# A change to a kernel

A Trainium2 kernel in raw Bass. Each change is traced through the code before it is run; then its result is given, and at the end why.

## The inputs

From the reference program:

~~~python
kernel_name = 'mk_decoder_postln_d1_seqx_r4_299f48'
~~~

The reference program's inputs, by name, type and shape:

~~~text
x: float32 [8, 512, 256]
ctx_1024: float32 [8, 64, 256]
L0_attn_ln_g: float32 [256]
L0_attn_ln_b: float32 [256]
L0_attn_W_in: float32 [1024, 256]
L0_attn_conv_w: float32 [512, 4]
L0_attn_conv_b: float32 [512]
L0_attn_W_x: float32 [48, 512]
L0_attn_W_dt: float32 [512, 16]
L0_attn_dt_bias: float32 [512]
L0_attn_A_log: float32 [512, 16]
L0_attn_D: float32 [512]
L0_attn_W_out: float32 [256, 512]
L0_xattn_Wq: float32 [256, 256]
L0_xattn_Wk: float32 [256, 256]
L0_xattn_Wv: float32 [256, 256]
L0_xattn_gru_wih: float32 [768, 256]
L0_xattn_gru_whh: float32 [768, 256]
L0_xattn_gru_bih: float32 [768]
L0_xattn_gru_bhh: float32 [768]
L0_xattn_slot_norm_w: float32 [256]
L0_xattn_input_norm_w: float32 [256]
L0_ffn_W_fc: float32 [1024, 256]
L0_ffn_W_proj: float32 [256, 1024]
~~~

## The kernel

This version passes the check below. Parts that the changes do not touch are left out, as marked.

~~~python
from contextlib import ExitStack
import concourse.bass as bass
from concourse import mybir
F32 = mybir.dt.float32
BF16 = mybir.dt.bfloat16
ALU = mybir.AluOpType
ACT = mybir.ActivationFunctionType
AX = mybir.AxisListType
P = 128
BATCH, L, E = 8, 512, 256
DIN, NS, DTR, KC = 512, 16, 16, 4
M = 64
F = 4 * E
NI = 3
ET, DT, FT, TT = E // P, DIN // P, F // P, L // P
BC = 2 * NS
PAIRS = NS // 2
GROUPS = DT * PAIRS
LAG = 2
SCALE = float(E) ** -0.5
LN_EPS, RMS_EPS = 1e-5, 1e-6
BETA, THRESHOLD, STEPS = 0.9, 1.0, 5
HR = 3
COLS = {}
_at = 0
for _name, _n in (("conv_w", DT * KC), ("conv_b", DT), ("dt_bias", DT), ("A_log", DT * NS), ("D", DT),
                  ("bih", 6), ("bhh", 6), ("slot_w", ET), ("input_w", ET), ("ln_g", ET), ("ln_b", ET)):
    COLS[_name] = slice(_at, _at + _n)
# ... lines 29 to 35 stand in the diff
c_sq c_ve c_rs c_norm x_full pnT_ready g_ready vw_ready sq_ready lnss_done rsb_done sc_done mx_done nmx_done ex_done
rz_done an0_done lnv_done rt_done eps_done newton_done an_done trz_ready nh_ready v1_done v2_done n_ready d_done e_done h_done
xs_done x2_stat x2_aggr x2_ve x2_rs x2_norm x2T_ready
f_full f_relu f_sq fd_full y_copied spike out_res out_stat out_aggr out_ve out_rs out_norm
xin_load xres_load ctx_load out_store
""".split()
def decoder_layer(nc, x, ctx_in, cols_d, w_inT, w_xT, w_dtT, w_outT, wq_d, wk_d, wv_d, wihT, whhT, w_fcT, w_prT, out):
    with ExitStack() as ctx:
        def sb(name, shape, dt=F32):
            return ctx.enter_context(nc.sbuf_tensor(name, shape, dt))
        def ps(name, shape):
            return ctx.enter_context(nc.psum_tensor(name, shape, F32))
        w_in = sb("w_in", [P, ET, 2 * DIN])
# ... lines 49 to 61 left out
        ident = sb("ident", [P, P])
        ones = sb("ones", [P, M])
        mhalf = sb("mhalf", [P, TT])
        rms_eps = sb("rms_eps", [P, 1])
        sel32 = sb("sel32", [3 * BC, BC])
        sel = sb("sel", [3 * BC, BC], BF16)
        reg_a = sb("reg_a", [P, 2060 + HR * 1024])
# ... lines 69 to 75 stand in the diff
        bcr = reg_a[0:3 * BC, 0:L]
        dtin = reg_a[3 * BC:3 * BC + DTR, L:2 * L]
        xn = reg_y[:, 0:2, :].rearrange("p a (b e) -> p (a b) e", e=E)
        xnT = reg_y[:, 2:4, :]
        sp = reg_y
        yv = reg_y
        xin = sb("xin", [P, TT, E])
        xres = sb("xres", [P, TT, E])
        u2 = sb("u2", [P, DT, L])
        sz = sb("sz", [P, DT, L])
        dt = sb("dt", [P, DT, L])
        dtu = sb("dtu", [P, DT, L])
# ... lines 88 to 90 left out
        hT = sb("hT", [P, ET, L])
        x2 = sb("x2", [P, TT, E])
# ... lines 93 to 98 left out
        sc = sb("sc", [M, L])
        an = sb("an", [M, L])
        rt = sb("rt", [M, L])
        gT = sb("gT", [P, ET, M])
        pnT = sb("pnT", [P, ET, M])
        vw = sb("vw", [M, 3 * E])
# ... lines 105 to 111 stand in the diff
        px = ps("px", [P, 2, L])
        s = {n: ctx.enter_context(nc.semaphore(n)) for n in COUNTS}
        late_weights_in = ctx.enter_context(nc.semaphore("late_weights_in"))
        weights_in = ctx.enter_context(nc.semaphore("weights_in"))
        consts_done = ctx.enter_context(nc.semaphore("consts_done"))
        params_done = ctx.enter_context(nc.semaphore("params_done"))
        setup_full = ctx.enter_context(nc.semaphore("setup_full"))
        setup_copied = ctx.enter_context(nc.semaphore("setup_copied"))
# ... lines 120 to 123 left out
        def col(name, j):
            return cols[:, COLS[name].start + j:COLS[name].start + j + 1]
# ... lines 126 to 146 left out
            body(BATCH + 1, False, False, True)
        SLOTS = GROUPS + LAG + 1
        SPIKE_OPS = 2 + 3 * (STEPS - 1)
        plan = {}
# ... lines 151 to 177 stand in the diff
                    slot_step(*step)
        def chunk_end(g):
            c, r = divmod(g - LAG, PAIRS)
            return c - 1 if 1 <= c <= DT and r == 0 else None
        @block.sync
        def _(sp_):
            for dst, src in loads:
                sp_.dma_start(dst[:], src).then_inc(weights_in, 16)
            for dst, src in late_loads:
                sp_.dma_start(dst[:], src).then_inc(late_weights_in, 16)
            sp_.wait_ge(weights_in, 16 * len(loads))
            sp_.wait_ge(arrived, 4)
            sp_.sem_clear(range(s[COUNTS[0]].num, s[COUNTS[-1]].num + 1))
            sp_.sem_clear(arrived)
            sp_.sem_inc(go, 1)
            def body(i, mamba, slots, ffn):
# ... lines 194 to 200 stand in the diff
                    sp_.wait_ge(s["out_norm"], TT)
                    sp_.dma_start(tokens(out, i - 2), acc.rearrange("p (i e) -> p i e", e=E)).then_inc(s["out_store"], 16)
                    waits += ["out_store"]
                if mamba:
                    if slots:
                        sp_.wait_ge(s["pnT_ready"], 2)
                    sp_.dma_start(ctxt[:], ctx_in[bass.ds(i, 1)].rearrange("a m e -> (a m) e")).then_inc(s["ctx_load"], 16)
# ... lines 208 to 216 left out
        def _(pool):
            pool.memset(ones[:], 1.0).then_inc(consts_done, 1)
            pool.memset(mhalf[:], -0.5).then_inc(consts_done, 1)
            pool.memset(rms_eps[:], RMS_EPS).then_inc(consts_done, 1)
            pool.memset(ident[:], 0.0).then_inc(consts_done, 1)
            pool.wait_ge(consts_done, 4)
            pool.affine_select(out=ident[:], in_=ident[:], compare_op=ALU.not_equal, fill=1.0, base=0,
                               pattern=[[-1, P]], channel_multiplier=1).then_inc(consts_done, 1)
# ... lines 225 to 231 stand in the diff
                    pool.wait_ge(s["c_ve"], 1)
                    pool.tensor_tensor(small[:, 2:3], small[:, 1:2], mhalf[0:M, 0:1], ALU.pow).then_inc(s["c_rs"], 1)
                elif step == "cand":
                    pool.wait_ge(s["n_ready"], ET * (k + 1))
                    pool.tensor_tensor(nh, hT[:].rearrange("p a t -> p (a t)"), nn, ALU.subtract).then_inc(s["d_done"], 1)
                elif (step, k) == ("final", 1):
                    rstd("x2")
# ... lines 239 to 262 stand in the diff
                        q = g % PAIRS
                        pool.wait_ge(s["scan_done"], g + 1)
                        pool.wait_ge(s["cb_ready"], 2 * q + 2)
                        pool.tensor_tensor(h[:, g % HR], h[:, g % HR], cb[:, 2 * q:2 * q + 2], ALU.mult).then_inc(s["hc_done"], 1)
                    if mamba and chunk_end(g) is not None:
                        c = chunk_end(g)
                        pool.wait_ge(s["ypost_done"], c + 1)
                        pool.tensor_tensor(yv[:, c], yv[:, c], sz[:, c], ALU.mult).then_inc(s["yz_done"], 1)
# ... lines 271 to 276 left out
        def _(pe):
            def merge_weights():
                pe.wait_ge(late_weights_in, 16 * len(late_loads))
                for e1 in range(ET):
                    for d in range(ET):
                        mm = pe.matmul(px[:, e1, 0:E], wk[:, d, e1 * P:(e1 + 1) * P], wq[:, d, :], start=(d == 0), stop=(d == ET - 1))
                mm.then_inc(setup_full, 1)
                for e1 in range(ET):
                    pe.wait_ge(setup_copied, e1 + 1)
                    for j in range(2):
                        for d in range(ET):
# ... lines 288 to 294 stand in the diff
                    if k == 1:
                        pe.wait_ge(s["c_norm"], 1)
                        for e in range(ET):
                            mm = pe.transpose(px[:, 0, e * M:(e + 1) * M], ctxt[:, e * P:(e + 1) * P], ident[0:M, 0:M])
                        mm.then_inc(s["x_full"], 1)
                    if k == 2:
                        pe.wait_ge(s["pnT_ready"], 2)
                        for e in range(ET):
                            for d in range(ET):
                                mm = pe.matmul(px[:, 1, e * M:(e + 1) * M], mqk[:, d, e * P:(e + 1) * P], pnT[:, d],
                                               start=(d == 0), stop=(d == ET - 1))
                        mm.then_inc(s["x_full"], 1)
                    if k == 3:
                        for j in range(2):
                            if j == 1:
                                pe.wait_ge(s["g_ready"], 2)
                            for d in range(ET):
                                mm = pe.matmul(px[0:M, j, 0:384], pnT[:, d], wvih[:, d, j * 384:(j + 1) * 384],
                                               start=(d == 0), stop=(d == ET - 1))
                            mm.then_inc(s["x_full"], 1)
                    return
                f0 = 4 + 10 * k
                if step == "norm":
                    pe.wait_ge(s["vw_ready"], 2)
                    if k:
                        pe.wait_ge(s["h_done"], k)
# ... lines 321 to 346 stand in the diff
                    for e in range(ET):
                        mm = pe.matmul(px[:, b, :], whh[:, e, (4 + j) * P:(5 + j) * P], hT[:, e], start=(e == 0), stop=(e == ET - 1))
                    mm.then_inc(s["x_full"], 1)
                elif step == "cand_x":
                    b = (j + 1) % 2
                    pe.wait_ge(s["nh_ready"], ET * k + j + 1)
                    pe.matmul(px[:, b, :], vw[:, (4 + j) * P:(5 + j) * P], an[:], start=True, stop=True).then_inc(s["x_full"], 1)
                elif step == "up":
                    ffn_up(k)
                elif step == "final":
                    if k == 0:
                        pe.wait_ge(s["h_done"], NI)
                        pe.wait_ge(s["v2_done"], 2 * NI)
                        for i2 in range(TT):
                            for e in range(ET):
                                o = (i2 % 2) * E + e * P
                                mm = pe.transpose(px[:, i2 // 2, o:o + P], hT[:, e, i2 * P:(i2 + 1) * P], ident[:])
                        mm.then_inc(s["x_full"], 1)
                    if k == 2:
                        pe.wait_ge(s["x2_norm"], TT)
                        for e in range(ET):
# ... lines 368 to 383 stand in the diff
                for c in range(DT):
                    mm = pe.matmul(pb[0:3 * BC + DTR, 2, :], w_x[:, c], u2[:, c], start=(c == 0), stop=(c == DT - 1))
                mm.then_inc(s["pre_full"], 1)
            def dt_proj():
# ... lines 388 to 392 left out
            def z_proj(c):
                if c >= 2:
                    pe.wait_ge(s["sz_ready"], c - 1)
                bank = py if c % 2 else pc
                for e in range(ET):
                    mm = pe.matmul(bank[:], w_in[:, e, (DT + c) * P:(DT + c + 1) * P], xnT[:, e], start=(e == 0), stop=(e == ET - 1))
                mm.then_inc(s["z_full"], 1)
            def ffn_up(f):
                if f < 2:
                    pe.wait_ge(s["x2T_ready"], 2)
                else:
                    pe.wait_ge(s["f_relu"], f - 1)
                for e in range(ET):
                    mm = pe.matmul(px[:, f % 2, :], w_fc[:, e, f * P:(f + 1) * P], x2T[:, e], start=(e == 0), stop=(e == ET - 1))
                mm.then_inc(s["f_full"], 1)
            def out_proj(c):
                for i2 in range(TT):
                    mm = pe.matmul(pb[:, i2, 0:E], yv[:, c, i2 * P:(i2 + 1) * P], w_out[:, c], start=(c == 0), stop=(c == DT - 1))
                    if c == DT - 1:
                        mm.then_inc(s["op_full"], 1)
            def ffn_down(i2):
                if i2 == 0:
                    pe.wait_ge(s["f_sq"], FT)
                for f in range(FT):
                    mm = pe.matmul(px[:, i2 // 2, (i2 % 2) * E:(i2 % 2 + 1) * E], hid[:, f, i2 * P:(i2 + 1) * P], w_pr[:, f],
                                   start=(f == 0), stop=(f == FT - 1))
                mm.then_inc(s["fd_full"], 1)
# ... lines 420 to 426 stand in the diff
                for j in range(2):
                    mm = pe.matmul(pb[:, 2 * (g % 2) + j, :], sel[:, n + j:n + j + 1].to_broadcast([3 * BC, P]), bcs[:], start=True, stop=True)
                mm.then_inc(s["bcb_full"], 1)
            def cbm(n):
                if n:
                    pe.wait_ge(s["cb_ready"], n)
                else:
                    pe.wait_ge(s["sz_ready"], DT)
                pe.matmul(pc[:], sel[:, NS + n:NS + n + 1].to_broadcast([3 * BC, P]), bcs[:], start=True, stop=True).then_inc(s["cb_full"], 1)
            def hsum(g):
# ... lines 437 to 440 left out
                for j in range(2):
                    for i2 in range(TT):
                        cols_ = slice(i2 * P, (i2 + 1) * P)
                        mm = pe.matmul(py[:, cols_], h[:, g % HR, j, cols_], ident[:], is_transpose=True,
                                       start=(q == 0 and j == 0 and i2 == 0), stop=(q == PAIRS - 1 and j == 1), skip_group_check=True)
                mm.then_inc(s["hsum_done"], 1)
            def y_back(c):
                pe.wait_ge(s["yt_ready"], c + 1)
                for i2 in range(TT):
                    mm = pe.transpose(pc[:, i2 * P:(i2 + 1) * P], yv[:, c, i2 * P:(i2 + 1) * P], ident[:])
                mm.then_inc(s["yback_full"], 1)
            def body(i, mamba, slots, ffn):
                def filler(position):
# ... lines 454 to 474 stand in the diff
                        if g == 0:
                            bcb(0)
                            cbm(0)
                            cbm(1)
                        if g + 1 < GROUPS:
# ... lines 480 to 513 stand in the diff
        def _(act):
            def merge_weights():
                act.wait_ge(setup_full, 1)
                act.activation(mqk[:], px[:, :, 0:E], ACT.Copy).then_inc(setup_copied, 1)
                for e1 in range(ET):
                    act.wait_ge(setup_full, 2 + e1)
# ... lines 520 to 525 stand in the diff
                    if k == 0:
                        act.activation(sc[:, 0:E], ctxt[:], ACT.Square, accum_out=small[:, 0:1]).then_inc(s["c_sq"], 1)
                    if k == 1:
                        act.wait_ge(s["x_full"], 1)
                        for e in range(ET):
                            act.activation(pnT[:, e], px[:, 0, e * M:(e + 1) * M], ACT.Copy, scale=col("input_w", e)).then_inc(s["pnT_ready"], 1)
                    if k == 2:
                        act.wait_ge(s["x_full"], 2)
# ... lines 534 to 541 left out
                if step == "norm":
                    if k:
                        act.wait_ge(s["h_done"], k)
                    act.activation(nn, hT[:].rearrange("p a t -> p (a t)"), ACT.Square).then_inc(s["sq_ready"], 1)
                    act.wait_ge(s["x_full"], f0 + 1)
                    act.activation(rt[:], px[M:2 * M, 0, :], ACT.Ln, scale=1.0 / E, bias=rms_eps[M:2 * M, :]).then_inc(s["lnss_done"], 1)
                    act.wait_ge(s["lnss_done"], k + 1)
                    act.activation(rt[:], rt[:], ACT.Exp, scale=-0.5).then_inc(s["rsb_done"], 1)
# ... lines 550 to 561 stand in the diff
                elif step == "cand_h":
                    act.wait_ge(s["x_full"], f0 + 7 + j)
                    act.activation(nh[:, j * L:(j + 1) * L], px[:, (j + 1) % 2, :], ACT.Identity, scale=0.5,
                                   bias=half_b[:, 4 + j:5 + j]).then_inc(s["nh_ready"], 1)
                elif step == "up":
                    act.wait_ge(s["f_full"], k + 1)
# ... lines 568 to 573 stand in the diff
                        act.activation(nn[:, j * L:(j + 1) * L], nh[:, j * L:(j + 1) * L], ACT.Tanh,
                                       bias=col("bih", 4 + j)).then_inc(s["n_ready"], 1)
                elif step == "final" and k == 3:
                    for e in range(ET):
                        act.wait_ge(s["x_full"], 4 + 10 * NI + 2 + e)
                        act.activation(x2T[:, e], px[:, e, :], ACT.Copy).then_inc(s["x2T_ready"], 1)
            def body(i, mamba, slots, ffn):
                def filler(position):
# ... lines 582 to 625 stand in the diff
                    act.activation(cb[:, n], pc[:], ACT.Copy).then_inc(s["cb_ready"], 1)
                def decay(g):
                    c, n = g // PAIRS, 2 * (g % PAIRS)
                    if g == 0:
                        act.wait_ge(s["da_zero"], 1)
                    if g % PAIRS == 0:
                        act.wait_ge(s["dt_ready"], c + 1)
# ... lines 633 to 637 left out
                for g in range(SLOTS):
                    if mamba:
# ... lines 640 to 648 left out
                        if g > LAG and (g - LAG) % PAIRS == PAIRS - 1:
                            c = (g - LAG) // PAIRS
                            act.wait_ge(s["hsum_done"], PAIRS * (c + 1))
                            act.wait_ge(s["dt_ready"], DT)
                            act.activation(yv[:, c], py[:], ACT.Copy).then_inc(s["yt_ready"], 1)
# ... lines 654 to 660 stand in the diff
                        act.wait_ge(s["post_full"], e + 1)
                        act.activation(hT[:, e], pb[:, e, :], ACT.Copy).then_inc(s["hT_loaded"], 1)
                meet(act, i + 2)
            iterations(act, body)
        @block.vector
        def _(dve):
# ... lines 667 to 687 left out
            def norm_stats(name, src):
                st, mv, var, _ = stats[name]
                for i2 in range(TT):
                    dve.bn_stats(st[:, i2], src[:, i2]).then_inc(s[f"{name}_stat"], 1)
                dve.wait_ge(s[f"{name}_stat"], TT)
                for i2 in range(TT):
                    dve.bn_aggr(mv[:, i2], st[:, i2]).then_inc(s[f"{name}_aggr"], 1)
                dve.wait_ge(s[f"{name}_aggr"], TT)
# ... lines 696 to 707 stand in the diff
                    spike(k)
                elif step == "out_stats":
                    dve.wait_ge(s["out_res"], 1)
                    norm_stats("out", memv)
                elif step == "out_norm":
# ... lines 713 to 719 stand in the diff
                        dve.tensor_scalar(small[:, 1:2], small[:, 0:1], 1.0 / E, RMS_EPS, ALU.mult, ALU.add).then_inc(s["c_ve"], 1)
                    if k == 1:
                        dve.wait_ge(s["c_rs"], 1)
                        dve.tensor_scalar(ctxt[:], ctxt[:], small[:, 2:3], None, ALU.mult).then_inc(s["c_norm"], 1)
                    return
# ... lines 725 to 731 stand in the diff
                    dve.tensor_scalar(small[:, 4:5], small[:, 3:4], -1.0, None, ALU.mult).then_inc(s["nmx_done"], 1)
                elif step == "soft":
                    dve.wait_ge(s["ex_done"], k + 1)
                    dve.reciprocal(small[:, 6:7], small[:, 5:6]).then_inc(s["rz_done"], 1)
                    dve.wait_ge(s["rz_done"], k + 1)
                    dve.tensor_scalar(an[:], sc[:], small[:, 6:7], None, ALU.mult).then_inc(s["an0_done"], 1)
                elif step == "renorm":
# ... lines 739 to 767 left out
            def spike(n):
                if n == 0:
                    dve.tensor_scalar(cnt, y_sb, THRESHOLD, None, ALU.is_gt).then_inc(s["spike"], 1)
# ... lines 771 to 782 left out
                if k == 2:
                    ins = dve.scalar_tensor_tensor(cnt, mem, THRESHOLD, cnt, ALU.is_gt, ALU.add)
                ins.then_inc(s["spike"], 1)
            memv = mem.rearrange("p (i e) -> p i e", e=E)
            accv = acc.rearrange("p (i e) -> p i e", e=E)
# ... lines 788 to 797 stand in the diff
                            for c in (c0, c0 + 1):
                                if t == 0:
                                    dve.wait_ge(s["uacc_ready"], c + 1)
                                else:
                                    dve.wait_ge(s["conv_step"], 3 * c0 + 2 * t + c - c0 - 1)
                                dve.scalar_tensor_tensor(u2[:, c], upad[:, c, t:t + L], col("conv_w", c * KC + t), u2[:, c],
                                                         ALU.mult, ALU.add).then_inc(s["conv_step"], 1)
                filler("u")
# ... lines 806 to 818 stand in the diff
                    dve.wait_ge(s["bc_split"], 2)
                    dve.tensor_copy(bcs[BC:2 * BC], bcr[BC:2 * BC]).then_inc(s["bc_split"], 1)
# ... lines 821 to 827 stand in the diff
                    dve.wait_ge(s["bcb_full"], g + 1)
                    if g % PAIRS == 0:
                        dve.wait_ge(s["dtu_ready"], c + 1)
                    dve.tensor_tensor(pb[:, b:b + 2, :], pb[:, b:b + 2, :], dtu[:, c:c + 1, :].to_broadcast([P, 2, L]),
                                      ALU.mult).then_inc(s["mul_done"], 1)
# ... lines 833 to 840 left out
                for g in range(SLOTS):
                    if mamba:
# ... lines 843 to 852 left out
                        if g == MERGE_SLOT and not slots:
                            dve.wait_ge(late_weights_in, 16 * len(late_loads))
                            dve.tensor_scalar(w_out[:], w_out[:], 0.5, None, ALU.mult)
                    filler(g)
                if mamba:
                    dve.wait_ge(s["xres_load"], 16)
                    for i2 in range(TT):
                        dve.wait_ge(s["op_full"], i2 + 1)
# ... lines 861 to 866 stand in the diff
                    dve.tensor_copy(y_sb, px[:].rearrange("p a t -> p (a t)")).then_inc(s["y_copied"], 1)
                meet(dve, i + 2)
            iterations(dve, body)
# ... lines 870 to 898 left out
~~~

## The check

Each version is built for the chip and then run in the instruction-level simulator with its race detector on. The run must end, and the outputs must be finite and agree with the reference within bounds. A version can fail by a data race, a semaphore race, a deadlock, NaN or inf, wrong values, a read of memory that it has not written, or a refusal by the build. The simulator fills memory that was never written with NaN and refuses most reads of bytes that still belong to an earlier tile.

## Change 1, to the kernel above

~~~diff
--- before.py
+++ after.py
@@ -29,7 +29,7 @@
     _at += _n
 NCOLS = _at
 COUNTS = """
-pre_stat pre_aggr pre_ve pre_rs pre_norm pre_full xnT_ready upad_zero uacc_ready conv_step uth_ready u_ready
+next_stat next_aggr next_ve next_rs next_norm next_full xnT_ready pre_full upad_zero uacc_ready conv_step uth_ready u_ready
 z_full zth_ready sz_ready bc_split dtin_ready sp_abs sp_exp sp_ln dt_ready dtu_ready da_zero yt_ready yback_full
 cb_full cb_ready bcb_full da_ready mul_done scan_done hc_done hsum_done ypost_done yz_done
 op_full res_done post_stat post_aggr post_ve post_rs post_norm post_full hT_loaded
@@ -69,7 +69,6 @@
         reg_y = sb("reg_y", [P, DT, L])
         upad = reg_a[:, 0:2060].rearrange("p (c t) -> p c t", c=DT)
         d_a = reg_a[:, 0:2048].rearrange("p (s n t) -> p s n t", s=2, n=2)
-        th = reg_a[:, 2060:2060 + 2048].rearrange("p (s t) -> p s t", s=4)
         h = reg_a[:, 2060:].rearrange("p (s n t) -> p s n t", s=HR, n=2)
         h2 = reg_a[:, 2060:].rearrange("p (s t) -> p s t", s=HR)
         d_a2 = reg_a[:, 0:2048].rearrange("p (s t) -> p s t", s=2)
@@ -105,7 +104,7 @@
         ctxt = sb("ctxt", [M, E])
         small = sb("small", [M, 8])
         stats = {n: (sb(f"{n}_st", [P, TT, 6]), sb(f"{n}_mv", [P, TT, 2]), sb(f"{n}_var", [P, TT]),
-                     sb(f"{n}_rstd", [P, TT])) for n in ("pre", "post", "x2", "out")}
+                     sb(f"{n}_rstd", [P, TT])) for n in ("next", "post", "x2", "out")}
         pb = ps("pb", [P, 4, L])
         py = ps("py", [P, L])
         pc = ps("pc", [P, L])
@@ -151,27 +150,31 @@
         def place(position, *steps):
             plan.setdefault(position, []).extend(steps)
         def place_round(k, positions):
-            parts = ([("norm", k)], [("score", k)], [("soft", k)], [("renorm", k), ("gate", k, 0)], [("gate", k, 1)],
-                     [("gate", k, 2)], [("gate", k, 3)], [("cand_h", k, 0)], [("cand_h", k, 1), ("cand_x", k, 0)],
-                     [("cand_x", k, 1), ("cand", k)], [("update", k)])
+            parts = ([("norm", k)], [("score", k), ("gate_h", k, 0)], [("soft", k)], [("colsum", k), ("renorm", k)],
+                     [("gate_x", k, 0), ("gate_h", k, 1), ("gate_x", k, 1)], [("gate_h", k, 2), ("gate_x", k, 2)],
+                     [("gate_h", k, 3), ("gate_x", k, 3)], [("cand_h", k, 0), ("cand_h", k, 1)],
+                     [("cand_x", k, 0), ("cand_x", k, 1), ("cand", k)], [("update", k)])
             for position, part in zip(positions, parts):
                 place(position, *part)
-        place("start", ("ctx", 0))
-        place("norm", ("ctx", 1), *(("spike", n) for n in range(3)))
-        place("u", ("ctx", 2), ("ctx", 3))
-        place_round(0, ("z", "x", "x", "dt", "dt", "dt", 0, 1, 2, 3, 4))
-        place("x", *(("spike", n) for n in range(3, 8)))
-        place("dt", *(("spike", n) for n in range(8, SPIKE_OPS)))
-        place(0, ("out_stats",))
-        place(2, ("out_norm",))
-        place_round(1, range(5, 16))
-        place_round(2, range(16, 27))
-        place(27, ("final", 0), ("final", 1))
-        place(28, ("final", 2), ("final", 3))
-        place(24, ("next_stats",))
-        for f in range(FT):
-            place(min(29 + f, SLOTS - 1), ("up", f))
-        FFN_STEPS, MAMBA_STEPS = ("spike", "out_stats", "out_norm"), ("next_stats",)
+        place("start", ("ctx", 0), ("ctx", 1), *(("spike", n) for n in range(7)))
+        place("u", ("ctx", 2))
+        place("z", ("ctx", 3))
+        place("dt", *(("spike", n) for n in range(7, 11)))
+        place(0, *(("spike", n) for n in range(11, 13)))
+        place(1, ("sp_exp",), *(("spike", n) for n in range(13, SPIKE_OPS)))
+        place(2, ("sp_ln",), ("out_stats",))
+        place(3, ("out_norm",), ("dt", 1))
+        place(5, ("dt", 2))
+        place(7, ("dt", 3))
+        for k in range(NI):
+            place_round(k, range(10 * k, 10 * k + 10))
+        place(25, ("next_stats",))
+        place(10 * NI, ("final", 0), ("final", 1))
+        place(10 * NI + 1, ("final", 2), ("final", 3))
+        place(32, ("up", 0))
+        place(33, ("up", 1), ("up", 2))
+        UPS_AFTER = range(3, FT)
+        FFN_STEPS, MAMBA_STEPS = ("spike", "out_stats", "out_norm"), ("next_stats", "sp_exp", "sp_ln", "dt")
         def take(position, slot_step, mamba, slots, ffn):
             for step in plan.get(position, ()):
                 if ffn if step[0] in FFN_STEPS else mamba if step[0] in MAMBA_STEPS else slots:
@@ -194,7 +197,6 @@
                 waits = []
                 if mamba:
                     sp_.dma_start(xres[:], tokens(x, i)).then_inc(s["xres_load"], 16)
-                    sp_.wait_ge(s["pre_norm"], TT)
                     sp_.dma_start(xin[:], tokens(x, (i + 1) % BATCH)).then_inc(s["xin_load"], 16)
                     waits += ["xres_load", "xin_load"]
                 if ffn:
@@ -225,7 +227,7 @@
             def rstd(name):
                 pool.wait_ge(s[f"{name}_ve"], 1)
                 pool.tensor_tensor(stats[name][3][:], stats[name][2][:], mhalf[:], ALU.pow).then_inc(s[f"{name}_rs"], 1)
-            rstd("pre")
+            rstd("next")
             meet(pool, 1)
             def slot_step(step, k=0, j=0):
                 if (step, k) == ("ctx", 0):
@@ -239,24 +241,27 @@
                 elif step == "out_stats":
                     rstd("out")
                 elif step == "next_stats":
-                    rstd("pre")
+                    rstd("next")
+                elif step == "dt":
+                    step_size(k)
+            def step_size(c):
+                pool.wait_ge(s["sp_ln"], c + 1)
+                pool.tensor_tensor(dt[:, c], dt[:, c], sp[:, c], ALU.add).then_inc(s["dt_ready"], 1)
+                pool.wait_ge(s["dt_ready"], c + 1)
+                pool.tensor_tensor(dtu[:, c], dt[:, c], u2[:, c], ALU.mult).then_inc(s["dtu_ready"], 1)
             def body(i, mamba, slots, ffn):
                 def filler(position):
                     take(position, slot_step, mamba, slots, ffn)
                 if mamba:
                     pool.memset(upad[:, :, 0:KC - 1], 0.0).then_inc(s["upad_zero"], 1)
-                for position in ("start", "norm", "u", "z", "x"):
+                for position in ("start", "u", "z"):
                     filler(position)
                 if mamba:
                     pool.wait_ge(s["conv_step"], (KC - 1) * DT)
                     pool.wait_ge(s["bc_split"], 5)
-                    pool.wait_ge(s["pre_full"], 7 + DT)
+                    pool.wait_ge(s["pre_full"], 2 * DT + 1)
                     pool.memset(d_a[:, :, :, 0:1], 0.0).then_inc(s["da_zero"], 1)
-                    for c in range(DT):
-                        pool.wait_ge(s["sp_ln"], c + 1)
-                        pool.tensor_tensor(dt[:, c], dt[:, c], sp[:, c], ALU.add).then_inc(s["dt_ready"], 1)
-                        pool.wait_ge(s["dt_ready"], c + 1)
-                        pool.tensor_tensor(dtu[:, c], dt[:, c], u2[:, c], ALU.mult).then_inc(s["dtu_ready"], 1)
+                    step_size(0)
                 filler("dt")
                 for g in range(SLOTS):
                     if mamba and g < GROUPS:
@@ -288,7 +293,15 @@
                             mm = pe.matmul(px[:, j, 0:384], wv[:, d, e1 * P:(e1 + 1) * P], wih[:, d, j * 384:(j + 1) * 384],
                                            start=(d == 0), stop=(d == ET - 1))
                     mm.then_inc(setup_full, 1)
+            def next_transposes():
+                pe.wait_ge(s["next_norm"], TT)
+                for e in range(ET):
+                    for i2 in range(TT):
+                        mm = pe.transpose(pb[:, 2 + e, i2 * P:(i2 + 1) * P], xn[:, i2, e * P:(e + 1) * P], ident[:])
+                    mm.then_inc(s["next_full"], 1)
             pe.wait_ge(weights_in, 16 * len(loads))
+            pe.wait_ge(consts_done, 5)
+            next_transposes()
             meet(pe, 1)
             def slot_step(step, k=0, j=0):
                 if step == "ctx":
@@ -321,26 +334,26 @@
                         pe.wait_ge(s["v2_done"], 2 * k)
                     pe.wait_ge(s["sq_ready"], k + 1)
                     for e in range(ET):
-                        pe.matmul(px[0:M, 1, :], gT[:, e], hT[:, e], start=(e == 0), stop=(e == ET - 1))
+                        pe.matmul(px[0:M, 0, :], gT[:, e], hT[:, e], start=(e == 0), stop=(e == ET - 1))
                         mm = pe.matmul(px[M:2 * M, 0, :], ones[:, 0:M], nn[:, e * L:(e + 1) * L], start=(e == 0), stop=(e == ET - 1))
                     mm.then_inc(s["x_full"], 1)
-                elif step == "soft":
+                elif step == "colsum":
+                    pe.wait_ge(s["sc_done"], k + 1)
+                    pe.wait_ge(s["lnss_done"], k + 1)
                     pe.wait_ge(s["an0_done"], k + 1)
-                    pe.wait_ge(s["lnss_done"], k + 1)
                     pe.matmul(px[0:M, 0, :], ones[0:M, :], an[:], start=True, stop=True).then_inc(s["x_full"], 1)
-                elif step == "gate":
+                elif step == "gate_h":
                     b = (j + 1) % 2
-                    if j == 0:
-                        pe.wait_ge(s["sc_done"], k + 1)
-                    elif j == 1:
+                    if j == 1:
                         pe.wait_ge(s["eps_done"], k + 1)
-                    else:
+                    elif j > 1:
                         pe.wait_ge(s["trz_ready"], 4 * k + j - 1)
                     for e in range(ET):
                         pe.matmul(px[:, b, :], whh[:, e, j * P:(j + 1) * P], hT[:, e], start=(e == 0), stop=False)
+                elif step == "gate_x":
                     if j == 0:
                         pe.wait_ge(s["an_done"], k + 1)
-                    pe.matmul(px[:, b, :], vw[:, j * P:(j + 1) * P], an[:], start=False, stop=True).then_inc(s["x_full"], 1)
+                    pe.matmul(px[:, (j + 1) % 2, :], vw[:, j * P:(j + 1) * P], an[:], start=False, stop=True).then_inc(s["x_full"], 1)
                 elif step == "cand_h":
                     b = (j + 1) % 2
                     pe.wait_ge(s["trz_ready"], 4 * k + 3 + j)
@@ -368,16 +381,9 @@
                             for i2 in range(TT):
                                 mm = pe.transpose(px[:, e, i2 * P:(i2 + 1) * P], x2[:, i2, e * P:(e + 1) * P], ident[:])
                             mm.then_inc(s["x_full"], 1)
-            def pre_a():
-                pe.wait_ge(s["pre_norm"], TT)
+            def u_proj(c):
                 for e in range(ET):
-                    for i2 in range(TT):
-                        mm = pe.transpose(pb[:, e, i2 * P:(i2 + 1) * P], xn[:, i2, e * P:(e + 1) * P], ident[:])
-                    mm.then_inc(s["pre_full"], 1)
-            def u_proj(c):
-                pe.wait_ge(s["xnT_ready"], 2)
-                for e in range(ET):
-                    mm = pe.matmul(pb[:, (2 + c) % 4, :], w_in[:, e, c * P:(c + 1) * P], xnT[:, e], start=(e == 0), stop=(e == ET - 1))
+                    mm = pe.matmul(pb[:, c, :], w_in[:, e, c * P:(c + 1) * P], xnT[:, e], start=(e == 0), stop=(e == ET - 1))
                 mm.then_inc(s["pre_full"], 1)
             def x_proj():
                 pe.wait_ge(s["u_ready"], DT)
@@ -420,7 +426,7 @@
             def bcb(g):
                 n = 2 * (g % PAIRS)
                 if g < 2:
-                    pe.wait_ge(s["sp_abs"], DT)
+                    pe.wait_ge(s["sp_abs"], 2 * g + 2)
                     pe.wait_ge(s["bc_split"], 5)
                 else:
                     pe.wait_ge(s["scan_done"], g - 1)
@@ -454,21 +460,18 @@
                     take(position, slot_step, mamba, slots, ffn)
                 filler("start")
                 if mamba:
-                    pre_a()
-                filler("norm")
-                if mamba:
                     for c in range(DT):
                         u_proj(c)
                 filler("u")
                 if mamba:
-                    for c in range(DT):
-                        z_proj(c)
+                    z_proj(0)
+                    z_proj(1)
                 filler("z")
                 if mamba:
                     x_proj()
-                filler("x")
-                if mamba:
                     dt_proj()
+                    z_proj(2)
+                    z_proj(3)
                 filler("dt")
                 for g in range(SLOTS):
                     if mamba:
@@ -480,34 +483,39 @@
                             bcb(g + 1)
                         if g + 1 < PAIRS:
                             cbm(2 * g + 2)
-                            cbm(2 * g + 3)
                         if chunk_end(g) is not None:
                             y_back(chunk_end(g))
                         if LAG <= g < GROUPS + LAG:
                             hsum(g - LAG)
+                        if g + 1 < PAIRS:
+                            cbm(2 * g + 3)
                         if g == MERGE_SLOT and not slots:
                             merge_weights()
                     filler(g)
-                    if mamba and g == GROUPS + LAG - 1:
-                        pe.wait_ge(s["scan_done"], GROUPS)
-                        pe.wait_ge(s["yz_done"], DT - 1)
-                        for c in range(DT - 1):
-                            out_proj(c)
+                if mamba:
+                    pe.wait_ge(s["scan_done"], GROUPS)
+                    pe.wait_ge(s["yz_done"], DT - 1)
+                    for c in range(DT - 1):
+                        out_proj(c)
+                    pe.wait_ge(s["yz_done"], DT)
+                    out_proj(DT - 1)
+                if slots:
+                    for f in UPS_AFTER:
+                        ffn_up(f)
+                if mamba:
+                    next_transposes()
                 if slots:
                     ffn_down(0)
                     ffn_down(1)
-                if mamba:
-                    pe.wait_ge(s["yz_done"], DT)
-                    out_proj(DT - 1)
-                if slots:
-                    ffn_down(2)
-                    ffn_down(3)
                 if mamba:
                     pe.wait_ge(s["post_norm"], TT)
                     for e in range(ET):
                         for i2 in range(TT):
                             mm = pe.transpose(pb[:, e, i2 * P:(i2 + 1) * P], x1[:, i2, e * P:(e + 1) * P], ident[:])
                         mm.then_inc(s["post_full"], 1)
+                if slots:
+                    ffn_down(2)
+                    ffn_down(3)
                 meet(pe, i + 2)
             iterations(pe, body)
         @block.scalar
@@ -520,6 +528,11 @@
                     act.activation(wvih[:, e1, :].rearrange("p (j n) -> p j n", n=384), px[:, :, 0:384], ACT.Copy).then_inc(setup_copied, 1)
             act.wait_ge(weights_in, 16 * len(loads))
             act.activation(neg_a[:], cols[:, COLS["A_log"]], ACT.Exp).then_inc(a_done, 1)
+            def next_copies():
+                for e in range(ET):
+                    act.wait_ge(s["next_full"], e + 1)
+                    act.activation(xnT[:, e], pb[:, 2 + e, :], ACT.Identity, scale=col("ln_g", e), bias=col("ln_b", e)).then_inc(s["xnT_ready"], 1)
+            next_copies()
             meet(act, 1)
             def slot_step(step, k=0, j=0):
                 if step == "ctx":
@@ -550,12 +563,12 @@
                 elif step == "score":
                     act.wait_ge(s["nmx_done"], k + 1)
                     act.activation(sc[:], sc[:], ACT.Exp, bias=small[:, 4:5], accum_out=small[:, 5:6]).then_inc(s["ex_done"], 1)
-                elif step == "soft":
+                elif step == "colsum":
                     act.wait_ge(s["x_full"], f0 + 2)
                     act.activation(rt[:], px[0:M, 0, :], ACT.Ln, bias=rms_eps[0:M, :]).then_inc(s["lnv_done"], 1)
                     act.wait_ge(s["lnv_done"], k + 1)
                     act.activation(rt[:], rt[:], ACT.Exp, scale=-1.0).then_inc(s["rt_done"], 1)
-                elif step == "gate":
+                elif step == "gate_x":
                     act.wait_ge(s["x_full"], f0 + 3 + j)
                     act.activation(xs[:, j // 2, (j % 2) * L:(j % 2 + 1) * L], px[:, (j + 1) % 2, :], ACT.Tanh, scale=0.5,
                                    bias=half_b[:, j:j + 1]).then_inc(s["trz_ready"], 1)
@@ -568,6 +581,12 @@
                     act.activation(hid[:, k], px[:, k % 2, :], ACT.Relu).then_inc(s["f_relu"], 1)
                     act.wait_ge(s["f_relu"], k + 1)
                     act.activation(hid[:, k], hid[:, k], ACT.Square).then_inc(s["f_sq"], 1)
+                elif step == "sp_exp":
+                    act.activation(sp[:, 1:], sp[:, 1:], ACT.Exp, scale=-1.0).then_inc(s["sp_exp"], 1)
+                elif step == "sp_ln":
+                    act.wait_ge(s["sp_exp"], 2)
+                    for c in range(1, DT):
+                        act.activation(sp[:, c], sp[:, c], ACT.Ln, bias=1.0).then_inc(s["sp_ln"], 1)
                 elif step == "cand":
                     for j in range(ET):
                         act.wait_ge(s["v2_done"], ET * k + j + 1)
@@ -582,44 +601,39 @@
                     take(position, slot_step, mamba, slots, ffn)
                 filler("start")
                 if mamba:
-                    for e in range(ET):
-                        act.wait_ge(s["pre_full"], e + 1)
-                        act.activation(xnT[:, e], pb[:, e, :], ACT.Identity, scale=col("ln_g", e), bias=col("ln_b", e)).then_inc(s["xnT_ready"], 1)
-                filler("norm")
-                if mamba:
                     act.wait_ge(s["upad_zero"], 1)
                     for j in range(DT):
-                        act.wait_ge(s["pre_full"], 3 + j)
-                        act.activation(upad[:, j, KC - 1:], pb[:, (2 + j) % 4, :], ACT.Copy)
-                        act.activation(u2[:, j], pb[:, (2 + j) % 4, :], ACT.Identity, scale=col("conv_w", j * KC + KC - 1),
+                        act.wait_ge(s["pre_full"], j + 1)
+                        act.activation(upad[:, j, KC - 1:], pb[:, j, :], ACT.Copy)
+                        act.activation(u2[:, j], pb[:, j, :], ACT.Identity, scale=col("conv_w", j * KC + KC - 1),
                                        bias=col("conv_b", j)).then_inc(s["uacc_ready"], 1)
                 filler("u")
+                def z_tanh(j):
+                    act.wait_ge(s["z_full"], j + 1)
+                    act.activation(sz[:, j], (py if j % 2 else pc)[:], ACT.Tanh, scale=0.5).then_inc(s["zth_ready"], 1)
+                def softplus_parts(c):
+                    act.wait_ge(s["pre_full"], DT + 2 + c)
+                    act.activation(dt[:, c], pb[:, c, :], ACT.Relu, bias=col("dt_bias", c))
+                    act.activation(sp[:, c], pb[:, c, :], ACT.Abs, bias=col("dt_bias", c)).then_inc(s["sp_abs"], 1)
                 if mamba:
                     for j in range(DT):
                         act.wait_ge(s["conv_step"], 6 * (j // 2) + 5 + j % 2)
-                        if j >= 2:
-                            act.wait_ge(s["u_ready"], j - 1)
-                        act.activation(th[:, j % 2], u2[:, j], ACT.Tanh, scale=0.5).then_inc(s["uth_ready"], 1)
-                    for j in range(DT):
-                        act.wait_ge(s["z_full"], j + 1)
-                        if j >= 2:
-                            act.wait_ge(s["sz_ready"], j - 1)
-                        act.activation(th[:, 2 + j % 2], (py if j % 2 else pc)[:], ACT.Tanh, scale=0.5).then_inc(s["zth_ready"], 1)
+                        act.activation(dtu[:, j], u2[:, j], ACT.Tanh, scale=0.5).then_inc(s["uth_ready"], 1)
+                    z_tanh(0)
+                    z_tanh(1)
                 filler("z")
                 if mamba:
-                    act.wait_ge(s["pre_full"], 7)
+                    act.wait_ge(s["pre_full"], DT + 1)
                     act.activation(dtin, pb[3 * BC:3 * BC + DTR, 2, :], ACT.Copy).then_inc(s["dtin_ready"], 1)
-                filler("x")
-                if mamba:
-                    for c in range(DT):
-                        act.wait_ge(s["pre_full"], 8 + c)
-                        act.activation(dt[:, c], pb[:, c, :], ACT.Relu, bias=col("dt_bias", c))
-                        act.activation(sp[:, c], pb[:, c, :], ACT.Abs, bias=col("dt_bias", c)).then_inc(s["sp_abs"], 1)
-                    act.wait_ge(s["sp_abs"], DT)
-                    act.activation(sp[:], sp[:], ACT.Exp, scale=-1.0).then_inc(s["sp_exp"], 1)
+                    softplus_parts(0)
+                    act.wait_ge(s["sp_abs"], 1)
+                    act.activation(sp[:, 0], sp[:, 0], ACT.Exp, scale=-1.0).then_inc(s["sp_exp"], 1)
                     act.wait_ge(s["sp_exp"], 1)
-                    for c in range(DT):
-                        act.activation(sp[:, c], sp[:, c], ACT.Ln, bias=1.0).then_inc(s["sp_ln"], 1)
+                    act.activation(sp[:, 0], sp[:, 0], ACT.Ln, bias=1.0).then_inc(s["sp_ln"], 1)
+                    for c in range(1, DT):
+                        softplus_parts(c)
+                    z_tanh(2)
+                    z_tanh(3)
                 filler("dt")
                 def cb_copy(n):
                     act.wait_ge(s["cb_full"], n + 1)
@@ -654,7 +668,11 @@
                         if g == MERGE_SLOT and not slots:
                             merge_weights()
                     filler(g)
-                if mamba:
+                if slots:
+                    for f in UPS_AFTER:
+                        slot_step("up", f)
+                if mamba:
+                    next_copies()
                     if slots:
                         act.wait_ge(s["x_full"], 4 + 10 * NI + 1)
                     for e in range(ET):
@@ -696,12 +714,12 @@
                 dve.tensor_scalar(var[:], mv[:, :, 1], LN_EPS, None, ALU.add).then_inc(s[f"{name}_ve"], 1)
             def norm_apply(name, src, dst):
                 _, mv, _, rstd = stats[name]
-                if name != "pre":
-                    dve.wait_ge(s[f"{name}_rs"], 1)
+                dve.wait_ge(s[f"{name}_rs"], 1)
                 for i2 in range(TT):
                     dve.tensor_scalar(dst[:, i2], src[:, i2], mv[:, i2, 0:1], rstd[:, i2:i2 + 1], ALU.subtract,
                                       ALU.mult).then_inc(s[f"{name}_norm"], 1)
-            norm_stats("pre", xin)
+            norm_stats("next", xin)
+            norm_apply("next", xin, xn)
             meet(dve, 1)
             def slot_step(step, k=0, j=0):
                 if step == "spike":
@@ -713,7 +731,7 @@
                     norm_apply("out", memv, accv)
                 elif step == "next_stats":
                     dve.wait_ge(s["xin_load"], 16)
-                    norm_stats("pre", xin)
+                    norm_stats("next", xin)
                 if step == "ctx":
                     if k == 0:
                         dve.wait_ge(s["c_sq"], 1)
@@ -725,7 +743,7 @@
                 f0 = 4 + 10 * k
                 if step == "score":
                     dve.wait_ge(s["rsb_done"], k + 1)
-                    dve.tensor_tensor(sc[:], px[0:M, 1, :], rt[:], ALU.mult).then_inc(s["sc_done"], 1)
+                    dve.tensor_tensor(sc[:], px[0:M, 0, :], rt[:], ALU.mult).then_inc(s["sc_done"], 1)
                     dve.wait_ge(s["sc_done"], k + 1)
                     dve.tensor_reduce(small[:, 3:4], sc[:], AX.X, ALU.max).then_inc(s["mx_done"], 1)
                     dve.wait_ge(s["mx_done"], k + 1)
@@ -788,10 +806,10 @@
             def body(i, mamba, slots, ffn):
                 def filler(position):
                     take(position, slot_step, mamba, slots, ffn)
+                def gate(c):
+                    dve.wait_ge(s["zth_ready"], c + 1)
+                    dve.scalar_tensor_tensor(sz[:, c], sz[:, c], 1.0, (py if c % 2 else pc)[:], ALU.add, ALU.mult).then_inc(s["sz_ready"], 1)
                 filler("start")
-                if mamba:
-                    norm_apply("pre", xin, xn)
-                filler("norm")
                 if mamba:
                     for c0 in (0, 2):
                         for t in range(KC - 1):
@@ -806,13 +824,12 @@
                 if mamba:
                     for c in range(DT):
                         dve.wait_ge(s["uth_ready"], c + 1)
-                        dve.scalar_tensor_tensor(u2[:, c], th[:, c % 2], 1.0, u2[:, c], ALU.add, ALU.mult).then_inc(s["u_ready"], 1)
-                    for c in range(DT):
-                        dve.wait_ge(s["zth_ready"], c + 1)
-                        dve.scalar_tensor_tensor(sz[:, c], th[:, 2 + c % 2], 1.0, (py if c % 2 else pc)[:], ALU.add, ALU.mult).then_inc(s["sz_ready"], 1)
+                        dve.scalar_tensor_tensor(u2[:, c], dtu[:, c], 1.0, u2[:, c], ALU.add, ALU.mult).then_inc(s["u_ready"], 1)
+                    gate(0)
+                    gate(1)
                 filler("z")
                 if mamba:
-                    dve.wait_ge(s["pre_full"], 7)
+                    dve.wait_ge(s["pre_full"], DT + 1)
                     dve.tensor_copy(bcs[:], pb[0:3 * BC, 2, :]).then_inc(s["bc_split"], 1)
                     dve.wait_ge(s["bc_split"], 1)
                     dve.tensor_tensor(bcr, pb[0:3 * BC, 2, :], bcs[:], ALU.subtract).then_inc(s["bc_split"], 1)
@@ -821,7 +838,8 @@
                     dve.tensor_copy(bcs[2 * BC:3 * BC], bcr[2 * BC:3 * BC]).then_inc(s["bc_split"], 1)
                     dve.wait_ge(s["bc_split"], 4)
                     dve.tensor_tensor(bcs[2 * BC:3 * BC], bcr[2 * BC:3 * BC], bcs[2 * BC:3 * BC], ALU.subtract).then_inc(s["bc_split"], 1)
-                filler("x")
+                    gate(2)
+                    gate(3)
                 filler("dt")
                 def mul(g):
                     c, b = g // PAIRS, 2 * (g % 2)
@@ -861,6 +879,7 @@
                         dve.scalar_tensor_tensor(xres[:, i2], xres[:, i2], 2.0, pb[:, i2, 0:E], ALU.mult, ALU.add).then_inc(s["res_done"], 1)
                     dve.wait_ge(s["res_done"], TT)
                     norm_stats("post", xres)
+                    norm_apply("next", xin, xn)
                     norm_apply("post", xres, x1)
                 if slots:
                     dve.wait_ge(s["fd_full"], TT)
~~~

### Trace

1. Hunks in the diff's order.
 - COUNTS: `pre_*` statistics become `next_*`, and `pre_full` moves after `xnT_ready`.
 - `th` is removed. The stats tiles are renamed.
 - Plan: new positions. `gate` splits into `gate_h` and `gate_x`, `soft` yields `colsum`, and `sp_exp`, `sp_ln`, `dt` become steps.
 - sync: the `pre_norm` wait before the `xin` load goes.
 - pool: `step_size(c)` on dt and dtu. The `da_zero` guard becomes `pre_full` 9.
 - PE: `next_transposes` into pb banks 2 and 3. The score moves to px bank 0. `u_proj` uses bank c. `z_proj(2)` and `z_proj(3)` move behind `dt_proj`. `bcb` waits `2 * g + 2`. The tail is reordered.
 - ACT: `next_copies`, tanh into dtu and sz, `softplus_parts`, and softplus steps in slots 1 and 2.
 - DVE: `norm_apply("next")` in the prologue and tail, and `gate(c)` in place on sz.

2. Prologue. DVE raises `next_stat`, `next_aggr` and `next_ve`. Pool's `rstd("next")` raises `next_rs` to 1, and DVE's `norm_apply` waits for it and raises `next_norm` to 4. PE waits `consts_done` 5 (ident) and `next_norm` 4, then raises `next_full` to 2. ACT copies into `xnT`, raising `xnT_ready`. No cycle appears. DVE's wait for the first `xin` load lies in unprinted lines. The meet helper is also left out.

3. Is `xin` overwritten while still read? The load in body i starts after the meet, and the reads of the previous `xin` (`norm_apply("next", xin, xn)`) precede that meet on DVE. `next_stats` waits `xin_load` 16 before the new reads. That access is ordered if the meet does what its place implies.

4. `pre_full` counts in a mamba body. `u_proj` gives 1 to 4, `x_proj` gives 5, and `dt_proj` gives 6 to 9 (its body is left out, but the consumer `DT + 2 + c` gives 6, 7, 8, 9). ACT waits `j + 1` for u, DVE and ACT wait 5 for x, and pool waits `2 * DT + 1` = 9. The counts agree.

5. dtu as scratch. ACT writes `dtu[:, j]` and DVE reads it, raising `u_ready`. Pool's `step_size(0)` writes `dtu[:, 0]` after `sp_ln` 1. That follows `pre_full` 6, which follows `x_proj`, which waits `u_ready` 4. So the scratch has been consumed.

6. sz in place. `z_tanh(0)` waits `z_full` 1 and writes `sz[:, 0]`. `gate(0)` waits `zth_ready` 1, reads pc and raises `sz_ready` to 1. `z_proj(2)` waits `sz_ready` 1 before rewriting pc, and `z_proj(3)` waits 2 before py. The banks are protected. The other operand of these matmuls is `xnT[:, e]`, which needs its own check because the block moved.

7. Addresses: `xnT = reg_y[:, 2:4, :]` and `sp = reg_y` are unchanged lines. So `xnT[:, 0]` is the same memory as `sp[:, 2]`, and `xnT[:, 1]` the same as `sp[:, 3]`. Before the change all four `z_proj` calls preceded `x_proj` on PE, and ACT wrote sp only after `pre_full` reached 8 or more in the old count. Those values come from `dt_proj`, later in PE's order, so the matmuls reading xnT had finished.

8. After the change PE runs `x_proj()`, `dt_proj()`, `z_proj(2)`, `z_proj(3)`. ACT by hand:
 - c=0: waits `pre_full` 6 and writes `sp[:, 0]`, then Exp and Ln on it. This is old xn, whose PE reads ended before the meet.
 - c=1: waits 7 and writes `sp[:, 1]`, also xn.
 - c=2: waits 8 and writes `sp[:, 2]`, which is `xnT[:, 0]`.
 - c=3: waits 9 and writes `sp[:, 3]`, which is `xnT[:, 1]`.
 Only then come `z_tanh(2)` and `z_tanh(3)`, with waits on `z_full` 3 and 4.

9. Does anything hold ACT's c=2 write until `z_proj(3)` has read xnT? `pre_full` 8 is raised by the third `dt_proj` matmul, before `z_proj(2)` on PE, so it says nothing about later matmuls. `z_full` 3 and 4 are waited for only after the writes. In the reverse direction, `z_proj` waits only `sz_ready`, raised by DVE's `gate(0)` and `gate(1)`, which precede DVE's `pre_full` 5 wait. Neither direction has an edge. Even an edge from ACT to PE would hand softplus data to the matmul. The Trainium skill's big-picture page states that engines run in parallel and are ordered only by semaphores. This is an unordered read and write of SBUF, in the first mamba body.

10. Softplus step in slot 1: `act.activation(sp[:, 1:], ...)` has no `sp_abs` wait, though ACT itself wrote `sp[:, 3]` earlier. PE's `bcb(1)` waits `sp_abs` 4 before `cbm(2)`, so an ACT wait on `cb_full` might carry it. Those ACT lines are left out, so this stays open.

11. Round steps. The score in px[0:M] and the sum in px[M:2M] share bank 0. DVE reads the score after `rsb_done`, which follows ACT's Ln read. `colsum` overwrites rows 0:M after `sc_done` and `lnss_done`. `gate_h` 0 opens bank 1 while `colsum` uses bank 0, so the groups do not meet. `x_full` still steps f0+1, f0+2, f0+3 and onward.

12. Tail. `out_proj` fills banks 0 to 3, and DVE reads all four and waits `res_done` 4 before `next_norm`, so `next_transposes` into banks 2 and 3 comes after those reads. Writing xn over yv follows `op_full` 4. Post transposes use banks 0 and 1. No cycle shows in the order PE, DVE, ACT.

13. Weighing. The xnT/sp overlap of steps 7 to 9 is met in the first mamba body, on every schedule, as a missing order between PE reads and ACT writes. Actual values may survive if PE gets there first, since ACT does four activations before `sp[:, 2]`, but a race detector needs only the missing edge. The open point in step 10 would be of the same class. Nothing earlier stops the build or hangs. The forecast is a data race.

Verdict before the run: it fails with a data race (chance of passing: 4 in 100).

### Result

The version failed with a data race.

~~~text
RaceCondition: Single-core race (core 0)
WRITE(reg_y) without proper synchronization with prior op READ(reg_y) which is PE instruction #31, but this WRITE is only synchronized with PE instructions through #27.
Prior Instruction I-653 :  PE Matmult wait:S[sz_ready]>=2 out=[dt.float32@py_set:[[512, 128], [1, 512]]] in=[dt.float32@reg_y_set+1024:[[2048, 128], [1, 512]], dt.float32@w_in_set+896:[[2048, 128], [1, 128]]] start_tensor_calc=True stop_tensor_calc=False tile_size=(128, 128) tile_position=(0, 0) 
Current Instruction I-2839 : ACT Activation out=[dt.float32@reg_y_set+1024:[[2048, 128], [1, 512]]] in=[dt.float32@pb_set+1024:[[2048, 128], [1, 512]], dt.float32@cols_set+22:[[112, 128], [1, 1]], 1, 0] func=ActivationFunctionType.Abs  update:S[sp_abs]++1
~~~

## Trying a fix

Steps 7 to 9 found this fault. The prior I-653, PE #31 with `sz_ready` >= 2, is `z_proj(3)` reading `xnT[:, 0]` at `reg_y` + 1024; the current I-2839 is the `Abs` write of `sp[:, 2]`, ordered only through #27. ACT needs `z_full` at `DT` first. The point that step 10 left open gets an `sp_abs` wait too.

~~~diff
--- before.py
+++ after.py
@@ -583,4 +583,5 @@
                     act.activation(hid[:, k], hid[:, k], ACT.Square).then_inc(s["f_sq"], 1)
                 elif step == "sp_exp":
+                    act.wait_ge(s["sp_abs"], DT)
                     act.activation(sp[:, 1:], sp[:, 1:], ACT.Exp, scale=-1.0).then_inc(s["sp_exp"], 1)
                 elif step == "sp_ln":
@@ -632,4 +633,6 @@
                     act.activation(sp[:, 0], sp[:, 0], ACT.Ln, bias=1.0).then_inc(s["sp_ln"], 1)
                     for c in range(1, DT):
+                        if c == 2:
+                            act.wait_ge(s["z_full"], DT)
                         softplus_parts(c)
                     z_tanh(2)
~~~

`z_full` 4 comes from the last matmul of `z_proj(3)`, so both xnT halves are read before `sp[:, 2]` or `sp[:, 3]` is written. No cycle shows: `z_proj(3)` needs `sz_ready` 2, which `gate(1)` raises earlier. The left-out `dt_proj` body likely waits for nothing later on ACT. `sp_abs` reaches 4 before slot 1. The main risk is another race in the moved tail or slots, hidden by this first one; a pass is more likely than not. Chance of passing: 77 in 100.

The patched version passed the check.

The pass confirms that waiting for `z_full` at `DT` cures the fault; the patched version was not run on a chip. It gives up the overlap of the last two softplus parts with the late `z_proj` calls, and it also holds the Relu into `dt[:, 2]`, which needs no such wait. Step 10 left open whether the `sp_abs` wait was missing; no run tested that hunk alone. The remark on `dt_proj` guesses at left-out lines.

## Why change 1 failed

The deciding rule is that engines are ordered only by semaphores, from the Trainium skill's big-picture page. In the original, every `z_proj` preceded `x_proj` and `dt_proj` on PE, so ACT's wait of `8 + c` covered their reads as well. A chip can be harmed, since the matmul may stream softplus data (not run).

The trace in hindsight. Steps 7 to 9 decided it: the alias, the waits by count, and the missing edge.

Step 13 is false in "ACT does four activations before `sp[:, 2]`". After `pre_full` 6 there are seven: Relu, Abs, Exp, Ln, Relu, Abs, and the Relu into `dt[:, 2]`. The finding does not depend on it.

Step 10's doubt is removed in the patched version by an `sp_abs` wait. Whether the left-out lines already gave that order is not settled by the run.

Steps 2 and 3 leaned on the unprinted meet helper, and step 4 on the unprinted body of `dt_proj`; the message's #27 fits the count inferred there.

To carry over. When a matmul moves later on its queue, list every name that aliases its input buffer, and check that each later overwrite is ordered after that matmul, directly or through another engine. A count that an earlier instruction of the matmul's queue raised does not give that order.
